# A change to a kernel

A Trainium2 kernel in raw Bass. Each change is traced through the code before it is run; then its result is given, and at the end why.

## The inputs

The reference program's inputs, by name, type and shape:

~~~text
x: float32 [100000, 128]
src: int32 [50000]
dst: int32 [50000]
edge_attr_32: float32 [50000, 32]
edge_type_8: int32 [50000]
L0_gnn_W: float32 [128, 128]
L0_gnn_b: float32 [128]
L1_gnn_weight: float32 [8, 128, 128]
L1_gnn_bias: float32 [128]
L2_gnn_W_enc1: float32 [128, 128]
L2_gnn_b_enc1: float32 [128]
L2_gnn_W_enc2: float32 [128, 64]
L2_gnn_b_enc2: float32 [64]
L2_gnn_W_dec1: float32 [64, 128]
L2_gnn_b_dec1: float32 [128]
L2_gnn_W_dec2: float32 [128, 128]
L2_gnn_b_dec2: float32 [128]
L3_gnn_W_fc: float32 [128, 128]
L3_gnn_W_attn: float32 [1, 288]
~~~

## The kernel

This version passes the check below. Parts that the changes do not touch are left out, as marked.

~~~python
import concourse.bass as bass
from concourse import mybir
from contextlib import ExitStack
F32 = mybir.dt.float32
F16 = mybir.dt.float16
I32 = mybir.dt.int32
ALU = mybir.AluOpType
ACT = mybir.ActivationFunctionType
AX = mybir.AxisListType
N, E, D, H2, DE, R = 100000, 50000, 128, 64, 32, 8
P = 128
EPS = 1e-5
# ... lines 13 to 21 left out
T = 392
LASTP = E // T
LASTN = E - LASTP * T
NPAIR = T // 2
RING = 6
# ... lines 27 to 29 left out
TX = T + 2 * AHEAD
# ... lines 31 to 38 left out
XW1 = P + 4
NCLEAR = NPAIR // 2
NRC = NCLEAR * CW
assert NRC >= NR
def needed(count):
    return not isinstance(count, int) or count > 0
class Count:
    def __init__(self, sem, base):
        self.sem, self.base = sem, base
    def after(self, n):
        return self.base + n
# ... lines 50 to 97 left out
class Pair:
    def __init__(self, r, u):
        while u >= UNROLL:
            r, u = r + 1, u - UNROLL
        while u < 0:
            r, u = r - 1, u + UNROLL
        self.r, self.u = r, u
        self.q = r * UNROLL + u
        self.n = r * (UNROLL // RING) + u // RING
        self.k, self.w = u % RING, u % 2
    def plus(self, d):
        return Pair(self.r, self.u + d)
def pair_loop(eng, *stages):
    most = max(lag for _, lag in stages)
    peeled = max(2, (most + 2 * UNROLL - 1) // UNROLL)
    def at(q):
        for fn, lag in stages:
            if 0 <= q - lag < NPAIR:
                fn(Pair((q - lag) // UNROLL, (q - lag) % UNROLL))
    for q in range(peeled * UNROLL):
        at(q)
    with eng.Fori(peeled, NPAIR // UNROLL) as r:
        for u in range(UNROLL):
            for fn, lag in stages:
                fn(Pair(r, u).plus(-lag) if lag else Pair(r, u))
    for q in range(NPAIR // UNROLL * UNROLL, NPAIR + most):
        at(q)
def uses(k):
    return len(range(k, NPAIR, RING))
def gnn(nc, x, src, dst, ea, et, w_l0, b_l0, w_l1, b_l1, we1, be1, we2, be2, wd1, bd1, wd2, bd2,
        w_fc, w_at, out):
    with ExitStack() as ctx:
        def sb(name, shape, dt=F32):
            return ctx.enter_context(nc.sbuf_tensor(name, shape, dt))
        def dram(name, shape, dt=F32):
            return nc.dram_tensor(name, shape, dt, kind="Internal").ap()
        made = {}
        def phase(family, per, counts, slotted=None, extra={}):
            def count(name, total):
                sem, base = made.get(f"{family}_{name}") or (ctx.enter_context(nc.semaphore(f"{family}_{name}")), 0)
                made[f"{family}_{name}"] = sem, base + total
                return Count(sem, base)
            names = {}
            for n in counts.split():
                name, _, times = n.partition(":")
                names[name] = count(name, per * int(times or 1) + extra.get(name, 0))
            for name, totals in (slotted or {}).items():
                names[name] = [count(f"{name}{i}", n) for i, n in enumerate(totals)]
            return names
        t_src = dram("t_src", (N, D))
        t_xs = dram("t_xs", (NRC, 2 * XW1))
        t_half = t_xs.rearrange("n (h f) -> (n h) f", h=2)
        t_acc = dram("t_acc", (NR, D))
        t_x = dram("t_x", (NR, D))
        t_y = dram("t_y", (N, H2))
        t_yacc = dram("t_yacc", (NRC, H2))
        t_sum = dram("t_sum", (NRC, D))
        t_z = dram("t_z", (T, P, D))
        t_d = dram("t_d", (T, P, D))
# ... lines 157 to 162 stand in the diff
        ioc = sb("ioc", [P, NC], F16)
        iop = sb("iop", [P, P], F16)
        earlier = sb("earlier", [P, 2, 2 * P])
        spare = sb("spare", [P, 2])
        zero = sb("zero", [P, 2 * D])
# ... lines 168 to 191 left out
        typ_f = sb("typ_f", [P, TX])
# ... lines 193 to 197 left out
        dis = [sb("dis_src", [P, NC]), sb("dis_dst", [P, NC])]
        mean_r = sb("mean_r", [P, NC])
        rstd_r = sb("rstd_r", [P, NC])
        ends = sb("ends", [P, 2, RING * 2], I32)
        gidx, didx = (ends[:, i, :].rearrange("p (k c) -> p k c", c=2) for i in range(2))
# ... lines 203 to 209 stand in the diff
        seq = sb("seq", [P, 2, 2, 2 * P])
        junk = sb("junk", [P, 2, 2 * P])
        g = sb("g", [P, RING, 2, D])
        sco = sb("sco", [P, 2, 2, 2])
        est = sb("est", [P, 2, 4, 6])
# ... lines 215 to 222 left out
        xT = sb("xT", [P, 2, 2 * 2 * P])
# ... lines 224 to 226 left out
        KD = K * D
        dense = sb("dense", [P, 15 * KD])
        def area(n):
            return dense[:, n * KD:(n + 1) * KD].rearrange("p (k f) -> p k f", k=K)
# ... lines 231 to 233 left out
        yin = [dense[:, (3 + i) * KD:(3 + i) * KD + K * H2].rearrange("p (k f) -> p k f", k=K) for i in range(3)]
        hb = [sb(f"hb{i}", [P, K, XW1]) for i in range(3)]
# ... lines 236 to 242 left out
        TURN = (1 * 512, 4 * 512)
# ... lines 244 to 246 left out
        zc_view = ps[:, ZC:ZC + KD].rearrange("f (k p) -> f k p", k=K)
# ... lines 248 to 251 left out
        hid_view = ps[:, HC:HC + KD].rearrange("f (k p) -> f k p", k=K)
        dec_view = ps[:, DC:DC + KD].rearrange("p (k f) -> p k f", k=K)
        row = dense[0:1, 13 * KD:13 * KD + 13 * P].rearrange("p (n f) -> p n f", n=13)
# ... lines 255 to 269 left out
        eas = [dense[:, i * EH * DE:(i + 1) * EH * DE].rearrange("p (t d) -> p t d", d=DE) for i in range(4)]
        prod = dense[:, 4 * EH * DE:5 * EH * DE].rearrange("p (t d) -> p t d", d=DE)
        se = sb("se", [P, T])
        xm = dense[:, 0:2 * R * 2 * P].rearrange("p (w r e) -> p w r e", w=2, r=R)
        gn = dense[:, 2 * R * 2 * P:2 * R * 2 * P + RING * 2 * XW1].rearrange("p (k c f) -> p k c f", k=RING, c=2)
# ... lines 275 to 280 stand in the diff
        xs = [dense[:, i * K * W2:(i + 1) * K * W2].rearrange("p (k f) -> p k f", k=K) for i in range(3)]
        x2 = [t[:, :, XW1:XW1 + D] for t in xs]
        h2 = [t[:, :, 0:D] for t in xs]
        ain2 = [dense[:, 3 * K * W2 + i * KD:3 * K * W2 + (i + 1) * KD].rearrange("p (k f) -> p k f", k=K) for i in range(3)]
        YO = 3 * K * W2 + 3 * KD
        yout = [dense[:, YO + i * K * H2:YO + (i + 1) * K * H2].rearrange("p (k f) -> p k f", k=K) for i in range(3)]
        assert YO + 3 * K * H2 <= 12 * KD
        gx = dense[:, 0:RING * 2 * W2].rearrange("p (k c f) -> p k c f", k=RING, c=2)
        scaled2 = dense[:, RING * 2 * W2:RING * 2 * (W2 + D)].rearrange("p (k c f) -> p k c f", k=RING, c=2)
        toty = dense[:, 0:RING * 2 * H2].rearrange("p (k c f) -> p k c f", k=RING, c=2)
        gy = dense[:, RING * 2 * H2:RING * 4 * H2].rearrange("p (k c f) -> p k c f", k=RING, c=2)
        scans = [dense[:, 9 * KD + i * TX:9 * KD + (i + 1) * TX] for i in range(10)]
# ... lines 293 to 306 left out
        carried = sb("carried", [P, 2])
# ... lines 308 to 313 left out
        gs3 = [dense[:, 9 * KD + i * GROUP * H2:9 * KD + (i + 1) * GROUP * H2].rearrange("p (c f) -> p c f", c=GROUP)
               for i in range(SLOTS)]
        gs2 = [t.rearrange("p k c f -> p (k c) f")[:, 0:GROUP, :] for t in (g, tot)] \
            + [xT.rearrange("p w (a f) -> p (w a) f", f=D)]
        below = dense[0:1, 0:(NB + 1) * NGROUP].rearrange("p (b g) -> p b g", b=NB + 1)
        yown = [dense[:, (3 + i) * KD + K * H2:(4 + i) * KD].rearrange("p (k f) -> p k f", k=K) for i in range(3)]
        heads = dense[:, 0:RING * 2 * D].rearrange("p (k c f) -> p k c f", k=RING, c=2)
        fresh = dense[:, RING * 2 * D:2 * RING * 2 * D].rearrange("p (k c f) -> p k c f", k=RING, c=2)
# ... lines 322 to 332 left out
        SP, AC, VE, PE, PO = range(5)
        def rows_of(table, b, p):
            return table[bass.ds(b * BR, p * K), :].rearrange("(p k) f -> p k f", k=K)
        def slots(n):
            return [n * len(range(u, NB + 1, SLOTS)) for u in range(SLOTS)]
        S0 = phase("setup", 1, "ld lde ldk zrow clear zero pad made calc deg hot mm root")
        LN = "copy bn mv var std rs sc "
        A0 = phase("node", NB + 1, LN + "nb h", {"ld": slots(16), "sto": slots(32)})
        EN = "ring kt s cnt mdup sidx mm tot scat:32 "
        GA = {"gath": [32 * len(range(k, NPAIR + AHEAD, RING)) for k in range(RING)]}
        E0 = phase("edge", NPAIR, EN + "hot count", GA, EXTRA)
        C0 = phase("target_degrees", 1, "v close root made shared turned keys kept")
        SW = {"keep": [16 * len(range(k, NPAIR, RING)) for k in range(RING)]}
        GP = {"gath": [32 * len(range(k, NPAIR, RING)) for k in range(RING)]}
        SC = {"scat": [32 * len(range(k, NPAIR, RING)) for k in range(RING)]}
# ... lines 348 to 353 stand in the diff
        E2 = phase("edge", NPAIR, "ring joined bn mv std rs sc nb h", GP)
        R2 = phase("runs", NPAIR, "first second scaled", SW)
        Z2 = phase("last_runs", 1, "made close total last:16")
        GL = {n: [m * len(range(u, NGROUP, SLOTS)) for u in range(SLOTS)] for n, m in (("load", 16), ("scat", 16 * GROUP))}
        G2 = phase("late", NGROUP, "index written2", GL)
        L2 = phase("node", NB + 1, LN + "nb join h sc2 dz scal tr trc mm relu mm2 y",
                   {"ld": slots(16), "lda": slots(16), "sto": slots(16), "stx": slots(16)})
        E3 = phase("edge", NPAIR, "ring", GP)
        R3 = phase("runs", NPAIR, "first second", SW)
        Z3 = phase("last_runs", 1, "made close total last:16")
        G3 = phase("late", NGROUP, "index written3", GL)
        L3 = phase("node", NB + 1, "sc own scal tr trc d1 d1c d2 xb x3",
                   {"ld": slots(16), "lda": slots(32), "sto": slots(16)})
        A3 = phase("node", NPAIR, "ring bn mv std rs nb h tr trc mm z dot e", {"gath": [0] * RING, "sto": [0] * RING})
        AE = phase("attributes", 1, "v", {"ld": [0] * 4})
        M3 = phase("softmax", 1, "v ready pe diff exp")
        B3 = phase("rows", NPAIR, "ring mul run", {"load": [0] * RING})
        R4 = phase("runs", NPAIR, "first second", SC)
        Z4 = phase("last_runs", 1, "made close total last:16")
        def edge_pool(gp, s, table, target, t_out, rows=None):
            def gath(p):
                gp.wait_ge(s["ring"].sem, s["ring"].after(p.q + 1))
                gp.sem_inc(tick, 1)
                for c in range(2):
                    gp.indirect_dma_start(rows[:, p.k, c, :], None, table,
                                          bass.IndirectOffsetOnAxis(ap=gidx[:, p.k, c:c + 1], axis=0)) \
                        .then_inc(s["gath"][p.k].sem, 16)
            if table is not None:
                for q in range(AHEAD):
                    gath(Pair(0, q))
            def body(p):
                if table is not None:
                    gath(p.plus(AHEAD))
# ... lines 387 to 396 left out
            pair_loop(gp, (body, 0))
            if table is not None:
                for q in range(NPAIR, NPAIR + AHEAD):
                    gp.wait_ge(s["gath"][q % RING].sem, s["gath"][q % RING].after(32 * (q // RING + 1)))
            gp.wait_ge(s["scat"].sem, s["scat"].after(32 * NPAIR))
        def edge_vector(v, s, gi, key, more=None, early=None, between=None):
            def ring(p):
                if needed(p.q - RING + 1):
                    v.wait_ge(s["scat"].sem, s["scat"].after((p.q - RING + 1) * 32))
                nc.vector.tensor_scalar(gidx[:, p.k, :], gi[:, bass.ds(p.q * 2, 2)], 1.0, None, ALU.mult)
                if more is not None:
                    more(p)
                nc.vector.tensor_scalar(keyr[:, p.k, :], key[:, bass.ds(p.q * 2, 2)], 1.0, None, ALU.mult) \
                    .then_inc(s["ring"].sem, 1)
            for q in range(AHEAD):
                ring(Pair(0, q))
            if early is not None:
                early(Pair(0, 0))
# ... lines 415 to 441 left out
        def edge_tensor(pe, s, width, ready, rows, ring, prologue=None, ahead=None, between=None, after=None):
# ... lines 443 to 472 left out
        def run_pool(gp, s, ready, target, rows, z, total, per=1):
# ... lines 474 to 489 left out
        def late_pool(gp, s, written, runs, target, rows):
            def load(r, u):
# ... lines 492 to 494 left out
                gp.dma_start(rows[u].rearrange("p c f -> p (c f)"),
                             runs[bass.ds((NGROUP - 1) * GE - (r * SLOTS + u) * GE, GE), :].rearrange("(p c) f -> p (c f)", c=GROUP)) \
                    .then_inc(s["load"][u].sem, 16)
                gp.tensor_copy(gq[:, u, :], keyg[:, bass.ds((NGROUP - 1) * GROUP - (r * SLOTS + u) * GROUP, GROUP)]).then_inc(s["index"].sem, 1)
            def begin(r, u):
                gp.wait_ge(s["index"].sem, s["index"].after(r * SLOTS + u + 1))
                gp.sem_inc(tick, 1)
                gp.wait_ge(s["load"][u].sem, s["load"][u].after(r * 16 + 16))
# ... lines 503 to 556 left out
        def run_close_tensor(pe, s, z, totals, width, joined=share):
            pe.wait_ge(s["second"].sem, s["second"].after(NPAIR))
# ... lines 559 to 572 left out
        def edge_stats(v, s, p, tiles, meanwhile):
            if needed(p.q - 1):
                v.wait_ge(s["nb"].sem, s["nb"].after(p.q - 1))
            for j, t in enumerate(tiles):
                i = nc.vector.bn_stats(est[:, p.w, j, :], t)
            i.then_inc(s["bn"].sem, 1)
            v.wait_ge(s["bn"].sem, s["bn"].after(p.q + 1))
            meanwhile(p)
            for j in range(len(tiles)):
                i = nc.vector.bn_aggr(emv[:, p.w, j, :], est[:, p.w, j, :])
            i.then_inc(s["mv"].sem, 1)
# ... lines 584 to 637 left out
        def ln_sync(sp, s, table):
            def load(r, u, p):
# ... lines 640 to 653 left out
        def ln_vector(v, s, d_src):
            def body(r, u, p):
# ... lines 656 to 660 left out
                nc.vector.tensor_scalar(rstd_r[0:p, bass.ds(b * K, K)], rs[0:p, :], 1.0, None, ALU.mult)
                nc.vector.scalar_tensor_tensor(out=mean_r[0:p, bass.ds(b * K, K)], in0=mv[0:p, :, 0], scalar=-1.0,
# ... lines 663 to 677 left out
        def _(sp):
# ... lines 679 to 687 left out
            sp.dma_start(asb[:, :], w_at[0:1, 0:D].to_broadcast([P, D])).then_inc(S0["ld"].sem, 16)
# ... lines 689 to 691 left out
            for row_t, bias in ((b0b, b_l0), (bd2b, bd2)):
                sp.dma_start(row_t[:, :], bias.rearrange("(a n) -> a n", a=1).to_broadcast([P, D])).then_inc(S0["ld"].sem, 16)
            sp.dma_start(aeb[:, :], w_at[0:1, D:D + DE].to_broadcast([P, DE])).then_inc(S0["ld"].sem, 16)
# ... lines 695 to 708 left out
            def clear_sums(i):
                sp.dma_start(t_xs[i * CW:(i + 1) * CW, 0:XW1].rearrange("(p k) f -> p k f", k=8), zrow) \
                    .then_inc(S0["clear"].sem, 16)
            sp.wait_ge(S0["zrow"].sem, S0["zrow"].after(1))
            for i in range(NCLEAR):
                clear_sums(i)
            for table in (t_acc, out):
                sp.dma_start(table[N:NR, :].rearrange("(p c) f -> p (c f)", c=2), zero[:, :]).then_inc(S0["zero"].sem, 16)
            sp.wait_ge(S0["zero"].sem, S0["zero"].after(16 * 2))
# ... lines 718 to 724 stand in the diff
                for lo, hi in ((0, 112), (112, LASTP)):
                    sp.dma_start(eas[i][lo:hi], ea[lo * T:hi * T, :].rearrange("(p t) d -> p t d", t=T)
                                 [:, i * EH:(i + 1) * EH, :]).then_inc(AE["ld"][i].sem, 16)
                n = min(max(LASTN - i * EH, 0), EH)
                if n:
# ... lines 730 to 747 left out
            def conv0_store(r, u, p):
                b = r * SLOTS + u
                sp.wait_ge(L0["res"].sem, L0["res"].after(b + 1))
                sp.dma_start(t_xs[bass.ds(b * BR, p * K), XW1:2 * XW1].rearrange("(p k) f -> p k f", k=K), hb[u][0:p]) \
# ... lines 752 to 755 left out
            def clear(table, rows, paced):
                def body(p):
                    if p.u % 2 == 0:
                        sp.wait_ge(paced.sem, paced.after(p.q + 1))
                        sp.sem_inc(tock, 1)
                        sp.dma_start(table[bass.ds((p.r * UNROLL + p.u) * (CW // 2), CW), :].rearrange("(p k) f -> p k f", k=8),
# ... lines 762 to 768 stand in the diff
                sp.wait_ge(R2["scaled"].sem, R2["scaled"].after(p.q + 1))
                sp.dma_start(t_run2[0:T * P, :].rearrange("(p t) f -> p t f", t=T)[:, bass.ds(p.q * 2, 2), :],
                             scaled2[:, p.k, :, :]).then_inc(R2["keep"][p.k].sem, 16)
            pair_loop(sp, (clear(t_yacc, zrow[:, :, 0:H2], E2["h"]), 0), (keep_runs2, 1))
            sp.wait_ge(CL["zeroed"].sem, CL["zeroed"].after(32 * NCLEAR))
# ... lines 774 to 788 left out
            def enc_sums(r, u, p):
# ... lines 790 to 793 left out
                groups = sp.value_load(need[0:1, bass.ds(b, 1)], min_val=1, max_val=NGROUP)
                sp.wait_ge(G2["written2"].sem, G2["written2"].after(groups))
                sp.sem_inc(tock, 1)
                sp.dma_start(ain2[u][0:p], rows_of(t_sum, NB - b, p)).then_inc(L2["lda"][u].sem, 16)
# ... lines 798 to 807 left out
            def keep_runs3(p):
                sp.wait_ge(R3["second"].sem, R3["second"].after(p.q + 1))
                sp.dma_start(t_run3[0:T * P, :].rearrange("(p t) f -> p t f", t=T)[:, bass.ds(p.q * 2, 2), :],
                             toty[:, p.k, :, :]).then_inc(R3["keep"][p.k].sem, 16)
            pair_loop(sp, (keep_runs3, 0))
            end_phase(sp, SP)
            def dec_sums(r, u, p):
# ... lines 815 to 819 left out
                groups = sp.value_load(need[0:1, bass.ds(b, 1)], min_val=1, max_val=NGROUP)
# ... lines 821 to 850 left out
            def load_rows(p):
                if needed(p.q - RING + 1):
                    sp.wait_ge(B3["run"].sem, B3["run"].after(p.q - RING + 1))
                sp.dma_start(g[:, p.k, :, :], t_z[bass.ds(p.q * 2, 2), :, :].rearrange("c p f -> p c f")) \
                    .then_inc(B3["load"][p.k].sem, 16)
                sp.dma_start(heads[:, p.k, :, :], t_d[bass.ds(p.q * 2, 2), :, :].rearrange("c p f -> p c f")) \
                    .then_inc(B3["load"][p.k].sem, 16)
# ... lines 858 to 860 left out
        def _(gp):
            gp.memset(zrow, 0.0).then_inc(S0["zrow"].sem, 1)
            for t in hb:
                gp.memset(t[:, :, D:XW1], 0.0)
            gp.memset(ident[:, :], 0.0).then_inc(S0["made"].sem, 1)
# ... lines 866 to 1027 left out
        def _(v):
# ... lines 1029 to 1034 left out
            for f, i32 in ((src_f, src_i), (dst_f, dst_i), (typ_f, typ_i)):
# ... lines 1036 to 1038 left out
            for f, hp, hc in ((src_f, hpar[0], hcol[0]), (dst_f, hpar[1], hcol[1])):
# ... lines 1040 to 1044 left out
                link(nc.vector.scalar_tensor_tensor(out=tb[:, :], in0=ta[:, :], scalar=-float(BR), in1=f[:, 0:T],
                                                    op0=ALU.mult, op1=ALU.add))
                floor_div(hp[:, :], tb[:, :], K)
                link(nc.vector.scalar_tensor_tensor(out=tb[:, :], in0=hp[:, :], scalar=-float(K), in1=tb[:, :],
                                                    op0=ALU.mult, op1=ALU.add))
                link(nc.vector.scalar_tensor_tensor(out=hc[:, :], in0=ta[:, :], scalar=float(K), in1=tb[:, :],
                                                    op0=ALU.mult, op1=ALU.add))
            def hot(pair):
                for c in range(2):
# ... lines 1054 to 1057 left out
                    nc.vector.tensor_scalar(oneh_p[:, slot, :], iop[:, :], hpar[0][:, bass.ds(t, 1)], None, ALU.is_equal)
                    nc.vector.tensor_scalar(oneh_c[:, slot, :], ioc[:, :], hcol[0][:, bass.ds(t, 1)], None, ALU.is_equal) \
                        .then_inc(S0["hot"].sem, 1)
            pair_loop(v, (hot, 0))
            v.wait_ge(S0["mm"].sem, S0["mm"].after(T + 1))
            for j in range(2):
                lo = j * NC // 2
                link(nc.vector.tensor_scalar(dis[0][:, lo:lo + NC // 2], ps[:, j * 512:j * 512 + NC // 2],
                                             1.0, None, ALU.add))
# ... lines 1067 to 1072 stand in the diff
            ln_vector(v, A0, dis[0])
            end_phase(v, VE)
            def target_hot(pair):
                if needed(pair.q - 1):
                    v.wait_ge(E0["count"].sem, E0["count"].after(pair.q - 1))
                for c in range(2):
                    t, slot = pair.q * 2 + c, pair.w * 2 + c
                    nc.vector.tensor_scalar(oneh_p[:, slot, :], iop[:, :], hpar[1][:, bass.ds(t, 1)], None, ALU.is_equal)
                    i = nc.vector.tensor_scalar(oneh_c[:, slot, :], ioc[:, :], hcol[1][:, bass.ds(t, 1)], None, ALU.is_equal)
                i.then_inc(E0["hot"].sem, 1)
            def attributes(i):
                n = min(max(LASTN - i * EH, 0), EH)
                v.wait_ge(AE["ld"][i].sem, AE["ld"][i].after(48 if n else 32))
                nc.vector.tensor_tensor(prod[0:LASTP], eas[i][0:LASTP], aeb[0:LASTP, :].rearrange("p (a d) -> p a d", a=1)
                                        .to_broadcast([LASTP, EH, DE]), ALU.mult).then_inc(AE["v"].sem, 1)
# ... lines 1088 to 1090 left out
                if n:
                    nc.vector.tensor_tensor(prod[96:P, 0:n], eas[i][96:P, 0:n], aeb[96:P, :]
                                            .rearrange("p (a d) -> p a d", a=1).to_broadcast([P - 96, n, DE]), ALU.mult) \
# ... lines 1094 to 1103 left out
            def keys_late():
# ... lines 1105 to 1109 left out
                chain(vec.scalar_tensor_tensor(out=ta[:, T - 1:T], in0=nextf[:, 1:2], scalar=float(2 * NR),
                                               in1=dst_f[:, T - 1:T], op0=ALU.mult, op1=ALU.add))
                vec.tensor_scalar(keyi[:, :], ta[:, :], 1.0, None, ALU.mult).then_inc(C0["keys"].sem, 1)
                chain(vec.tensor_scalar(tb[:, :], ta[:, :], float(2 * NR), float(2 * T * P), ALU.is_ge, ALU.mult))
                chain(vec.tensor_tensor(tb[:, :], tb[:, :], tcv[:, :], ALU.add))
                vec.tensor_reduce(nextf[:, 2:3], tb[:, :], AX.X, ALU.min)
                chain(vec.tensor_scalar(nextf[:, 3:4], spare[:, 0:1], float(T * P - N), None, ALU.add))
                vec.tensor_tensor(firsti[:, 0:1], nextf[:, 2:3], nextf[:, 3:4], ALU.min)
            def needs():
                vec = nc.vector
                chain(vec.tensor_copy(lastf[:, :], lastd[:, :, 1]))
                chain(vec.tensor_tensor(below, lastf.rearrange("p (a g) -> p a g", a=1).to_broadcast([1, NB + 1, NGROUP]),
                                        limits.rearrange("p (b a) -> p b a", a=1).to_broadcast([1, NB + 1, NGROUP]),
# ... lines 1123 to 1127 left out
            def e0_between(pair):
                target_hot(pair)
                if isinstance(pair.q, int) and pair.q == 0:
# ... lines 1131 to 1157 left out
            nc.vector.tensor_tensor_reduce(out=junk[:, 0, 0:P], in0=share[:, :], in1=earlier[:, 0, 0:P], scale=1.0,
# ... lines 1159 to 1178 left out
            def conv0_slot(r, u, p):
# ... lines 1180 to 1182 left out
                for slot, kept in ((sc, rstd_r), (nbi, mean_r)):
                    i = nc.vector.tensor_scalar(slot[0:p, u, :], kept[0:p, bass.ds(b * K, K)], 1.0, None, ALU.mult)
                i.then_inc(L0["sc"].sem, 1)
            def conv0_rest(r, u, p):
# ... lines 1187 to 1189 left out
                nc.vector.tensor_scalar(dz[0:p, u, :], dis[0][0:p, bass.ds(b * K, K)], 1.0, None, ALU.mult) \
                    .then_inc(L0["dz"].sem, 1)
                nc.vector.tensor_scalar(hb[u][0:p, :, D], dis[1][0:p, bass.ds(b * K, K)], 1.0, None, ALU.mult)
# ... lines 1193 to 1206 left out
            chain(nc.vector.tensor_copy(carried[:, 0:1], ps[:, 7 * 512:7 * 512 + 1]))
            chain(nc.vector.tensor_tensor_scan(tb[:, :], ta[:, :], hcol[0][:, :], carried[:, 0:1], ALU.mult, ALU.add))
# ... lines 1209 to 1212 left out
            nc.vector.tensor_tensor_reduce(out=ta[:, :], in0=tb[:, :], in1=normd[:, :], scale=1.0, scalar=0.0,
                                           op0=ALU.mult, op1=ALU.add, accum_out=carried[:, 1:2])
            node_loop(v, (conv0_slot, 0), (conv0_rest, 1))
            end_phase(v, VE)
            nc.vector.memset(zrow, 0.0).then_inc(CL["zrow"].sem, 1)
# ... lines 1218 to 1228 stand in the diff
            def mask(p):
# ... lines 1230 to 1237 stand in the diff
                v.wait_ge(E1["back"].sem, E1["back"].after(p.q + 1))
                run_sums(v, R1, p, tot1, *[ps[:, BACK[p.w] + c * P:BACK[p.w] + (c + 1) * P] for c in range(2)], 2)
            nc.vector.memset(tot1[:, :, :, D:XW1], 0.0)
            nc.vector.memset(last1[:, D:XW1], 0.0)
            run_start(v, Z1, tot1)
            pair_loop(v, (e1_stats, 3), (e1_scales, 4), (mask, 6), (e1_sums, 8), (e1_ring, 0))
            run_close_vector(v, Z1, last1[:, 0:D], D)
            end_phase(v, VE)
            def e2_ring(p):
                if needed(p.q - RING + 1):
                    v.wait_ge(R2["second"].sem, R2["second"].after(p.q - RING + 1))
                nc.vector.tensor_scalar(gidx[:, p.k, :], src_i[:, bass.ds(p.q * 2, 2)], 1.0, None, ALU.mult) \
                    .then_inc(E2["ring"].sem, 1)
            def e2_meanwhile(p):
                nc.vector.tensor_scalar(enorm[:, p.w, :], gx[:, p.k, :, XW1 + D], 1.0, None, ALU.mult)
            def e2_stats(p):
                v.wait_ge(E2["gath"][p.k].sem, E2["gath"][p.k].after(p.n * 32 + 32))
                nc.vector.tensor_tensor(g[:, p.k, :, :], gx[:, p.k, :, 0:D], gx[:, p.k, :, XW1:XW1 + D], ALU.add) \
                    .then_inc(E2["joined"].sem, 1)
                v.wait_ge(E2["joined"].sem, E2["joined"].after(p.q + 1))
                edge_stats(v, E2, p, [g[:, p.k, c, :] for c in range(2)], e2_meanwhile)
# ... lines 1259 to 1268 left out
            pair_loop(v, (e2_ring, 0), (e2_stats, 3), (e2_scales, 4), (e2_sums, 5))
            v.wait_ge(Z2["close"].sem, Z2["close"].after(1))
            nc.vector.tensor_scalar(msg[:, 0, 0, :], ps[:, SUMS:SUMS + D], carried[:, 1:2], None, ALU.mult) \
# ... lines 1272 to 1297 left out
            def norm_of(u, p, width, slot=dsl):
                return slot[0:p, u, :].rearrange("p (k a) -> p k a", a=1).to_broadcast([p, K, width])
            def enc_y(r, u, p):
                b = r * SLOTS + u
                nc.vector.tensor_scalar(dz[0:p, u, :], dis[1][0:p, bass.ds((NB - b) * K, K)], 1.0, None, ALU.mult) \
# ... lines 1303 to 1323 left out
            def dec_scale(r, u, p):
# ... lines 1325 to 1331 left out
                nc.vector.tensor_tensor(yin[u][0:p], yin[u][0:p], dz[0:p, u, :].rearrange("p (k a) -> p k a", a=1)
                                        .to_broadcast([p, K, H2]), ALU.mult).then_inc(L3["scal"].sem, 1)
            def dec_bias(r, u, p):
                v.wait_ge(L3["ld"][u].sem, L3["ld"][u].after(r * 16 + 16))
                nc.vector.tensor_tensor(xin[u][0:p], xin[u][0:p], bd2b[0:p, :].rearrange("p (a f) -> p a f", a=1)
                                        .to_broadcast([p, K, D]), ALU.add).then_inc(L3["xb"].sem, 1)
# ... lines 1338 to 1350 left out
            def score_ring(p):
                lo = p.u % RING * 2
                nc.vector.tensor_scalar(ends[:, :, lo:lo + 6], ends_i[:, :, bass.ds(p.q * 2, 6)], 1.0, None, ALU.mult) \
                    .then_inc(A3["ring"].sem, 1)
            score_ring(Pair(0, 0))
            def meanwhile(p):
                if needed(p.q - 3):
                    score(p.plus(-4))
                if p.u % 3 == 0 and not (isinstance(p.q, int) and p.q + 3 >= NPAIR):
                    score_ring(p.plus(3))
            def scores(p):
# ... lines 1362 to 1364 left out
                for n, (rows, other) in enumerate(((tot, asb), (fresh, vdb))):
                    i = nc.vector.tensor_tensor(junk[:, :, n * D:(n + 1) * D], rows[:, p.k, :, :],
                                                other[:, :].rearrange("p (a f) -> p a f", a=1).to_broadcast([P, 2, D]),
                                                ALU.mult)
                i.then_inc(A3["dot"].sem, 1)
                if isinstance(p.q, int) and p.q >= NPAIR - 4:
                    score(p)
            def score(p):
                v.wait_ge(A3["dot"].sem, A3["dot"].after(p.q + 1))
                nc.vector.tensor_reduce(e_[:, bass.ds(p.q * 2, 2)], junk[:, :, :], AX.X, ALU.add) \
                    .then_inc(A3["e"].sem, 1)
            def score_stats(p):
                v.wait_ge(A3["gath"][p.k].sem, A3["gath"][p.k].after(p.n * 64 + 64))
                edge_stats(v, A3, p, [t[:, p.k, c, :] for t in (g, gd) for c in range(2)],
# ... lines 1379 to 1382 left out
            pair_loop(v, (scores, 4), (score_stats, 0), (score_scales, 1))
# ... lines 1384 to 1387 left out
            def alpha_ring(p):
                if needed(p.q - RING + 1):
                    v.wait_ge(B3["mul"].sem, B3["mul"].after(p.q - RING + 1))
                nc.vector.tensor_scalar(alr[:, p.k, :], alpha[:, bass.ds(p.q * 2, 2)], 1.0, None, ALU.mult) \
                    .then_inc(B3["ring"].sem, 1)
            for q in range(AHEAD):
                alpha_ring(Pair(0, q))
            def b3_sums(p):
                alpha_ring(p.plus(AHEAD))
                v.wait_ge(B3["mul"].sem, B3["mul"].after(p.q + 1))
                run_sums(v, R4, p, tot, msg[:, p.w, 0, :], msg[:, p.w, 1, :])
                v.wait_ge(B3["load"][p.k].sem, B3["load"][p.k].after(p.n * 32 + 32))
# ... lines 1400 to 1402 left out
            pair_loop(v, (b3_sums, 0))
            run_close_vector(v, Z4, msg[:, 0, 0, :], D)
            end_phase(v, VE)
        @block.tensor
        def _(pe):
            pe.wait_ge(S0["made"].sem, S0["made"].after(5))
            pe.wait_ge(S0["ld"].sem, S0["ld"].after(16 * NLD))
            nc.tensor.transpose(ps[:, 2048:2048 + D], wn[:, :], ident[:, :])
# ... lines 1411 to 1416 stand in the diff
                                         oneh_c[:, slot, j * NC // 2:(j + 1) * NC // 2], start=first, stop=False)
                return i
            def close_counts(o):
                for j in range(2):
                    i = nc.tensor.matmul(ps[:, o + j * 512:o + j * 512 + NC // 2], zero16[:, :],
                                         oneh_c[:, 0, j * NC // 2:(j + 1) * NC // 2], start=False, stop=True)
                return i
            def count(p):
                for c in range(2):
                    t = p.q * 2 + c
                    pe.wait_ge(S0["hot"].sem, S0["hot"].after(t + 1))
                    counts(p.w * 2 + c, 0, isinstance(t, int) and t == 0).then_inc(S0["mm"].sem, 1)
            pair_loop(pe, (count, 0))
# ... lines 1430 to 1432 left out
            def target_count(p):
                pe.wait_ge(E0["hot"].sem, E0["hot"].after(p.q + 1))
                for c in range(2):
                    i = counts(p.w * 2 + c, CNT, isinstance(p.q, int) and p.q == 0 and c == 0)
# ... lines 1437 to 1439 left out
            nc.tensor.transpose(ps[:, P:2 * P], dst_f[:, 0:1].to_broadcast([P, P]), ident[:, :])
            nc.tensor.transpose(ps[:, 0:P], dst_f[:, T - 1:T].to_broadcast([P, P]), ident[:, :]) \
                .then_inc(C0["turned"].sem, 1)
            end_phase(pe, PE)
            def conv0_turn(r, u, p):
# ... lines 1445 to 1448 left out
                for k in range(K):
                    i = nc.tensor.transpose(ps[:, k * P:k * P + p], ain[u][0:p, k, :], ident[0:p, 0:p])
# ... lines 1451 to 1462 left out
            node_loop(pe, (conv0_turn, 0), (conv0_mm, 1))
            end_phase(pe, PE)
            def turn(p):
                pe.wait_ge(E1["h"].sem, E1["h"].after(p.q + 1))
                if needed(p.q - 1):
# ... lines 1468 to 1477 stand in the diff
                if needed(p.q - 1):
                    pe.wait_ge(E1["relu"].sem, E1["relu"].after(p.q - 1))
                o = XW + p.w * 512
                for k in range(R):
                    i = nc.tensor.matmul(ps[:, o:o + 2 * P], w1[:, k, :], xm[:, p.w, k, :], start=(k == 0),
                                         stop=(k == R - 1))
                i.then_inc(E1["xw"].sem, 1)
            def turn_back(p):
                pe.wait_ge(E1["relu"].sem, E1["relu"].after(p.q + 1))
                if needed(p.q - 1):
                    pe.wait_ge(R1["second"].sem, R1["second"].after(p.q - 1))
                for c in range(2):
                    o = BACK[p.w] + c * P
                    i = nc.tensor.transpose(ps[:, o:o + P], msg[:, p.w, c, :], ident[:, :])
                i.then_inc(E1["back"].sem, 1)
            pair_loop(pe, (turn, 0), (products, 1), (turn_back, 2))
# ... lines 1494 to 1499 left out
            def enc_turn(r, u, p):
# ... lines 1501 to 1504 left out
                for k in range(K):
                    i = nc.tensor.transpose(ps[:, k * P:k * P + p], ain2[u][0:p, k, :], ident[0:p, 0:p])
# ... lines 1507 to 1528 left out
            def dec_turn(r, u, p):
# ... lines 1530 to 1533 left out
                for j in range(K // 2):
                    i = nc.tensor.transpose(ps[:, j * P:j * P + p], yin[u][0:p, 2 * j:2 * j + 2, :]
                                            .rearrange("p k f -> p (k f)"), ident[0:p, 0:p])
# ... lines 1537 to 1559 left out
            def z_turn(p):
# ... lines 1561 to 1563 left out
                for c in range(2):
                    o = p.w * 512 + c * P
                    i = nc.tensor.transpose(ps[:, o:o + P], g[:, p.k, c, :], ident[:, :])
                i.then_inc(A3["tr"].sem, 1)
            def z_mm(p):
# ... lines 1569 to 1571 left out
                for c in range(2):
                    o = SUMS + p.w * 512 + c * P
                    i = nc.tensor.matmul(ps[:, o:o + P], xT[:, p.w, c * P:(c + 1) * P], wft[:, :], start=True, stop=True)
                i.then_inc(A3["mm"].sem, 1)
            pair_loop(pe, (z_turn, 0), (z_mm, 0))
            end_phase(pe, PE)
            for n, kind in enumerate(TURNS):
                pe.wait_ge(M3["ready"].sem, M3["ready"].after(n + 1))
                if kind == "row":
                    nc.tensor.transpose(ps[0:1, 0:P], col[:, n:n + 1], ident[:, :]).then_inc(M3["pe"].sem, 1)
                else:
                    nc.tensor.transpose(ps[:, 0:1], names["turned"], ident[0:1, 0:1]).then_inc(M3["pe"].sem, 1)
# ... lines 1584 to 1587 left out
        def _(a):
# ... lines 1589 to 1595 left out
            pair_loop(a, (e0_sums, 0))
# ... lines 1597 to 1599 left out
            def turned(signal, b, p, out_t, n, ready, free, func=ACT.Copy, bias=0.0):
# ... lines 1601 to 1617 left out
            def e1_root(p):
                edge_root(a, E1, p, 2)
            def e1_h(p):
                edge_relu(a, E1, p, [(gn[:, p.k, c, 0:D], gn[:, p.k, c, 0:D]) for c in range(2)], ers)
            def turned_out(p):
# ... lines 1623 to 1629 stand in the diff
                    a.wait_ge(E1["back"].sem, E1["back"].after(p.q - 1))
                a.wait_ge(E1["xw"].sem, E1["xw"].after(p.q + 1))
                nc.scalar.activation(msg[:, p.w, :, :], pair_of(XW + p.w * 512), ACT.Relu, bias=b1c[:, :]) \
                    .then_inc(E1["relu"].sem, 1)
            pair_loop(a, (e1_root, 0), (e1_h, 1), (turned_out, 2), (e1_relu, 4))
# ... lines 1635 to 1639 left out
            def e2_scaled(p):
# ... lines 1641 to 1643 left out
                for c in range(2):
                    i = nc.scalar.activation(scaled2[:, p.k, c, :], tot[:, p.k, c, :], ACT.Copy,
                                             scale=normd[:, bass.ds(p.q * 2 + c, 1)])
                i.then_inc(R2["scaled"].sem, 1)
            pair_loop(a, (e2_root, 0), (e2_body, 1), (e2_scaled, 3))
# ... lines 1649 to 1681 left out
            def z_turned(p):
# ... lines 1683 to 1685 left out
                nc.scalar.activation(xT[:, p.w, 0:2 * P], ps[:, p.w * 512:p.w * 512 + 2 * P], ACT.Copy) \
                    .then_inc(A3["trc"].sem, 1)
            def z_out(p):
# ... lines 1689 to 1692 left out
                nc.scalar.activation(tot[:, p.k, :, :], pair_of(SUMS + p.w * 512), ACT.Copy).then_inc(A3["z"].sem, 1)
# ... lines 1694 to 1705 left out
            def weigh(p):
# ... lines 1707 to 1709 left out
                a.wait_ge(B3["load"][p.k].sem, B3["load"][p.k].after(p.n * 32 + 32))
# ... lines 1711 to 1733 left out
~~~

## The check

Each version is built for the chip and then run in the instruction-level simulator with its race detector on. The run must end, and the outputs must be finite and agree with the reference within bounds. A version can fail by a data race, a semaphore race, a deadlock, NaN or inf, wrong values, a read of memory that it has not written, or a refusal by the build. The simulator fills memory that was never written with NaN and refuses most reads of bytes that still belong to an earlier tile. The race detector takes semaphore waits and drains, with what follows from them, as order. Queue order serves between TensorE's matmuls and transposes, except in the row-tile case below; on another engine it does not order a compute instruction's write after an earlier compute instruction's read, whatever the distance. It also counts as data races, when nothing orders them, two engines on one PSUM bank and 32-partition quadrant, reads included; two matmuls from different row tiles of one tiling mode into one bank and quadrant; and two Pool instructions in which different Q7 cores both read or both write the same 16 partitions, the cores being counted from each operand's start partition. A wait on an engine's compute instruction covers its earlier compute instructions. Most reads of SBUF or PSUM bytes last written under another tensor's name are refused, padding included.

## Change 1, to the kernel above

~~~diff
--- before.py
+++ after.py
@@ -157,6 +157,7 @@
         t_run2 = dram("t_run2", (T * P + P, D))
         t_run3 = dram("t_run3", (T * P + P, H2))
         t_key = dram("t_key", (T * P,), I32)
+        t_typ = dram("t_typ", (T, P))
         ps = ctx.enter_context(nc.psum_tensor("ps", [P, 4096], F32))
         ident = sb("ident", [P, P])
         ones = sb("ones", [P, P])
@@ -203,7 +204,6 @@
         sidx = sb("sidx", [P, RING, 2], I32)
         keyr = sb("keyr", [P, RING, 2])
         keyd = sb("keyd", [P, RING, 2])
-        typr = sb("typr", [P, RING, 2])
         alr = sb("alr", [P, RING, 2])
         cnt = sb("cnt", [P, 2, 2])
         mdup = sb("mdup", [P, 2, 2])
@@ -275,6 +275,10 @@
         EG = 2 * R * 2 * P + RING * 2 * XW1
         tot1 = dense[:, EG:EG + RING * 2 * XW1].rearrange("p (k c f) -> p k c f", k=RING, c=2)
         last1 = dense[:, EG + RING * 2 * XW1:EG + (RING * 2 + 1) * XW1]
+        TY = EG + (RING * 2 + 1) * XW1
+        tyrow = dense[:, TY:TY + RING * 2 * P].rearrange("p (k e) -> p k e", k=RING)
+        assert TY + RING * 2 * P <= 13 * KD
+        TQ = T // 4
         gd = dense[:, 0:RING * 2 * D].rearrange("p (k c f) -> p k c f", k=RING, c=2)
         zrow = dense[:, 13 * KD:13 * KD + 8 * XW1].rearrange("p (k f) -> p k f", k=8)
         W2 = 2 * XW1
@@ -348,6 +352,7 @@
         L0 = phase("node", NB + 1, "dz h tr trc mm z xh res sc",
                    {"ld": slots(16), "lda": slots(16), "sto": slots(16)})
         E1 = phase("edge", NPAIR, "ring bn mv std rs nb h tx txc masked xw relu back", GP)
+        TY1 = phase("rows", NPAIR, "", {"load": [16 * len(range(k, NPAIR, RING)) for k in range(RING)]})
         R1 = phase("runs", NPAIR, "first second", SC)
         CL = phase("clear", 1, "zrow zeroed")
         Z1 = phase("last_runs", 1, "made close total last:16")
@@ -718,7 +723,10 @@
             sp.wait_ge(S0["ld"].sem, S0["ld"].after(16 * NLD))
             sp.wait_ge(S0["lde"].sem, S0["lde"].after(16 * 6))
             end_phase(sp, SP)
+            sp.dma_start(t_typ.rearrange("(j t) p -> t j p", j=4), junk[0:TQ, :, :].rearrange("t a (b p) -> t (a b) p", b=2)) \
+                .then_inc(S0["zero"].sem, 16)
             ln_sync(sp, A0, x)
+            sp.wait_ge(S0["zero"].sem, S0["zero"].after(16 * 3))
             sp.wait_ge(S0["clear"].sem, S0["clear"].after(16 * NCLEAR))
             end_phase(sp, SP)
             for i in range(4):
@@ -762,7 +770,12 @@
                                      rows).then_inc(CL["zeroed"].sem, 16)
                 return body
             sp.wait_ge(CL["zrow"].sem, CL["zrow"].after(1))
-            pair_loop(sp, (clear(t_sum, zrow[:, :, 0:D], E1["masked"]), 0))
+            def types(p):
+                if needed(p.q - RING + 1):
+                    sp.wait_ge(E1["masked"].sem, E1["masked"].after(p.q - RING + 1))
+                sp.dma_start(tyrow[:, p.k, :], t_typ[bass.ds(p.q * 2, 2), :].rearrange("(a t) p -> a (t p)", a=1)
+                             .to_broadcast([P, 2 * P])).then_inc(TY1["load"][p.k].sem, 16)
+            pair_loop(sp, (types, 0), (clear(t_sum, zrow[:, :, 0:D], E1["masked"]), RING))
             sp.wait_ge(CL["zeroed"].sem, CL["zeroed"].after(16 * NCLEAR))
             end_phase(sp, SP)
             def keep_runs2(p):
@@ -1067,6 +1080,7 @@
             nc.vector.tensor_copy(w0t[:, :], ps[:, 2048:2048 + D])
             nc.vector.tensor_copy(wft[:, :], ps[:, 2048 + D:2048 + 2 * D])
             nc.vector.tensor_copy(vdb[:, :], ps[:, 2048 + 2 * D:2048 + 3 * D])
+            nc.vector.tensor_copy(junk[0:TQ, :, :], ps[0:TQ, 2560:2560 + 4 * P].rearrange("t (a e) -> t a e", a=2))
             v.wait_ge(S0["root"].sem, S0["root"].after(1))
             link(nc.vector.reciprocal(dis[0][:, :], dis[0][:, :]))
             end_phase(v, VE)
@@ -1218,11 +1232,11 @@
             def e1_ring(p):
                 nc.vector.tensor_scalar(gidx[:, p.k, :], src_i[:, bass.ds(p.q * 2, 2)], 2.0, 1.0, ALU.mult, ALU.add) \
                     .then_inc(E1["ring"].sem, 1)
-            def e1_types(p):
-                nc.vector.tensor_scalar(typr[:, p.k, :], typ_f[:, bass.ds(p.q * 2, 2)], 1.0, None, ALU.mult)
+            def e1_pause(p):
+                nc.vector.memset(carried[:, 0:1], 0.0)
             def e1_stats(p):
                 v.wait_ge(E1["gath"][p.k].sem, E1["gath"][p.k].after(p.n * 32 + 32))
-                edge_stats(v, E1, p, [gn[:, p.k, c, 0:D] for c in range(2)], e1_types)
+                edge_stats(v, E1, p, [gn[:, p.k, c, 0:D] for c in range(2)], e1_pause)
             def e1_scales(p):
                 edge_scales(v, E1, p, 2)
                 edge_bias(E1, p, 2, ers)
@@ -1230,8 +1244,9 @@
                 if needed(p.q - 1):
                     v.wait_ge(E1["xw"].sem, E1["xw"].after(p.q - 1))
                 v.wait_ge(E1["txc"].sem, E1["txc"].after(p.q + 1))
+                v.wait_ge(TY1["load"][p.k].sem, TY1["load"][p.k].after(p.n * 16 + 16))
                 for k in range(R):
-                    i = nc.vector.scalar_tensor_tensor(out=xm[:, p.w, k, :], in0=xT[:, p.w, 2 * P:4 * P], scalar=float(k),
+                    i = nc.vector.scalar_tensor_tensor(out=xm[:, p.w, k, :], in0=tyrow[:, p.k, :], scalar=float(k),
                                                        in1=xT[:, p.w, 0:2 * P], op0=ALU.is_equal, op1=ALU.mult)
                 i.then_inc(E1["masked"].sem, 1)
             def e1_sums(p):
@@ -1411,6 +1426,8 @@
             nc.tensor.transpose(ps[:, 2048 + D:2048 + 2 * D], wfn[:, :], ident[:, :])
             nc.tensor.matmul(ps[:, 2048 + 2 * D:2048 + 3 * D], acol[:, :].to_broadcast([D, P]), wfn[:, :],
                              start=True, stop=True)
+            for j in range(4):
+                nc.tensor.transpose(ps[0:TQ, 2560 + j * P:2560 + (j + 1) * P], typ_f[:, j * TQ:(j + 1) * TQ], ident[:, :])
             def counts(slot, o, first):
                 for j in range(2):
                     i = nc.tensor.matmul(ps[:, o + j * 512:o + j * 512 + NC // 2], oneh_p[:, slot, :],
@@ -1468,10 +1485,7 @@
                     pe.wait_ge(E1["txc"].sem, E1["txc"].after(p.q - 1))
                 for c in range(2):
                     o = TURN[p.w] + c * P
-                    nc.tensor.transpose(ps[:, o:o + P], gn[:, p.k, c, 0:D], ident[:, :])
-                for c in range(2):
-                    o = TURN[p.w] + (2 + c) * P
-                    i = nc.tensor.transpose(ps[:, o:o + P], typr[:, p.k, c:c + 1].to_broadcast([P, P]), ident[:, :])
+                    i = nc.tensor.transpose(ps[:, o:o + P], gn[:, p.k, c, 0:D], ident[:, :])
                 i.then_inc(E1["tx"].sem, 1)
             def products(p):
                 pe.wait_ge(E1["masked"].sem, E1["masked"].after(p.q + 1))
@@ -1623,7 +1637,7 @@
                 if needed(p.q - 1):
                     a.wait_ge(E1["masked"].sem, E1["masked"].after(p.q - 1))
                 a.wait_ge(E1["tx"].sem, E1["tx"].after(p.q + 1))
-                nc.scalar.activation(xT[:, p.w, :], ps[:, TURN[p.w]:TURN[p.w] + 4 * P], ACT.Copy) \
+                nc.scalar.activation(xT[:, p.w, 0:2 * P], ps[:, TURN[p.w]:TURN[p.w] + 2 * P], ACT.Copy) \
                     .then_inc(E1["txc"].sem, 1)
             def e1_relu(p):
                 if needed(p.q - 1):
~~~

### Trace

1. The diff, hunk by hunk.
- `t_typ`: DRAM, (392, 128), F32.
- `typr` removed from SBUF.
- `tyrow`: view of `dense` from `TY`, 6 slots of 256 floats; `TQ` = 98.
- `TY1`: phase in family `rows`, six `load` semaphores.
- SP after the setup `end_phase`: DMA `junk[0:TQ]` to `t_typ`, on `S0["zero"]`, with a wait for 16*3 after `ln_sync`.
- SP edge phase: new stage `types`; `clear` gets lag RING.
- Vector setup: copy of `ps[0:98, 2560:3072]` (bank 5) into `junk`.
- Vector edge phase: `e1_types` becomes `e1_pause`, a memset of `carried[:, 0:1]`; `mask` gains a load wait and reads `tyrow`.
- PE setup: four transposes of `typ_f` into bank 5. PE `turn`: the two type transposes go.
- Scalar `turned_out`: 2*P columns instead of 4*P.

2. Space. `XW1` = 132. `EG` = 4096 + 1584 = 5680; `TY` = 5680 + 13*132 = 7396; the end is 7396 + 1536 = 8932 floats. `zrow` takes 8*132 = 1056 floats from 13*KD inside 15*KD, so KD is at least 528; with D = 128 and KD = K*D that is K of at least 5, and 13*KD is at least 8320. `earlier` lines do not print K. NC and BR point to K = 8 (`zrow` with k=8, `K // 2` pairs), KD = 1024, so 8932 < 9216 = 9*KD. The scans are clear of it too.

3. Layout through DRAM. Transpose j reads `typ_f[:, j*98:(j+1)*98]`, [128, 98], and writes `ps[0:98, 2560 + j*128 ...]`, [98, 128]. The copy keeps column j*128 + p at partition t. The DMA sends this to row j*98 + t, column p, so `t_typ[tile, edge partition]` holds the type. For j = 3, t = 97 the row is 391. `types` reads rows 2q and 2q+1 as 256 values, which matches xT's order of c*P + p. The values are right if `typ_f` is complete.

4. Bank 5 in setup. `counts` at o = 0 writes banks 0 and 1; the weight transposes use 2048 to 2432 in bank 4. Columns 2560 to 3071 are a whole bank of their own. The vector copy follows `v.wait_ge(S0["mm"].sem, S0["mm"].after(T + 1))`, and the transposes precede all counted matmuls on PE, whose matmuls complete in order. The read of bank 5 is ordered. VectorE reads one PSUM operand and writes SBUF, which is legal.

5. The source of the new transposes. Who writes `typ_f`, and what does PE wait for? The writer is in the vector program: `for f, i32 in ((src_f, src_i), (dst_f, dst_i), (typ_f, typ_i))`, a conversion on VectorE from the loaded integers. The PE program begins:
`pe.wait_ge(S0["made"].sem, S0["made"].after(5))`
`pe.wait_ge(S0["ld"].sem, S0["ld"].after(16 * NLD))`
Then come two transposes, the `acol` matmul and the four new transposes, with no line between. The first wait on work derived from the edges is `pe.wait_ge(S0["hot"].sem, S0["hot"].after(t + 1))` in `count`, after the new transposes.

6. Could `ld` cover it? `ld` counts DMAs of weights and biases (`asb`, `b0b`, `aeb`). A separate count exists: `sp.wait_ge(S0["lde"].sem, S0["lde"].after(16 * 6))`. Six DMAs fit three edge arrays in two parts each, as `LASTP` = 127 full partitions and a remainder of 216. PE never waits for `lde` here. Even if it did, the conversion is a VectorE instruction, and a DMA count says nothing of it.

7. Could `made` cover it? The printed increment is on GPSIMD: `gp.memset(ident[:, :], 0.0).then_inc(S0["made"].sem, 1)`. The other four are left out. The constants PE and VectorE need (`ident`, `iop`, `ioc`, `zero16`) suit that count, while vector setup arithmetic goes through `link`. The vector lines 1036 to 1038 are not printed, so a `made` increment there cannot be excluded outright, but before this change PE had no use for `typ_f` in setup. Its only PE use was `typr`, several phases later. No printed line orders the VectorE write of `typ_f` before the PE read. The first trip: PE is free once weights and constants are ready; VectorE has to wait for the edges and do conversions in series, `typ_f` third.

8. What does the read meet? Without an order, it can meet NaN fill. The conflict on SBUF between a PE read and a VectorE write is there on every schedule.

9. `junk` after setup. VectorE writes it before its `end_phase`, and SP reads it after its own. SP waits for 48 on `zero` before the next `end_phase`; printed later writes of `junk` are after that. Whether `ln_vector` touches `junk` is in left-out lines. `t_typ` is complete before any `types` read.

10. `types` pacing. q = 0 to 5 issue at once; q = 6 waits for `masked` 1, the last reader of slot 0; q = 100 waits for 95, the reader of tile 94 in slot 4; q = 195 waits for 190. `mask` of pair q waits for 16*(n+1) on slot k: q = 6 needs 32 on slot 0. Two DMAs on one slot's semaphore are never in flight together. `clear` at lag 6 waits for `masked` q-5, the same value `types` has just met, so no cycle appears. Its last call comes at q = 201 for pair 195, and it skips odd `u`, so NCLEAR = 98 clears stay.

11. `TY1` totals are 16 per use, 33 uses for slots 0 to 3 and 32 for 4 and 5; `B3` then takes its base from `made`. That closes.

12. `e1_pause`. Repeated memsets of `carried[:, 0:1]` are on one engine, and the next pair's `bn` wait covers the previous memset. Later code reads `carried[:, 1:2]`, which is untouched. The scan that read column 0 is before an `end_phase`.

13. `turn` and `turned_out`. Both shrink to 256 columns; `mask` reads only `xT[..., 0:2 * P]`. The `tx`, `txc` and `masked` waits remain. No new gap.

14. Weighing. The layout, slots and counts hold. The four setup transposes read `typ_f` with nothing printed to order them after VectorE's conversion. The race exists on every schedule; NaN from an early read is its consequence and depends on timing. The forecast is a data race on `typ_f` between TensorE and VectorE, with the unseen `made` increments as the remaining doubt.

Verdict before the run: it fails with a data race (chance of passing: 23 in 100).

### Result

The version passed the check. It also gave the right result on a Trainium2 chip.

## Why change 1 passed

A near version failed with a data race:

~~~text
RaceCondition: Single-core race (core 0)
WRITE(dense) without proper synchronization with prior op READ(dense) which is PE instruction #4341, but this WRITE is only synchronized with PE instructions through #4340. The current op is SDMA packets on SWDGE queue 0 (qPoolDynamic) engines 0,1,2,3,4,5,6,7,8,9,10,11,12,13,14,15 (#802 on engine 0).
Prior Instruction I-11914 :  PE Matmult wait:S[edge_h]>=1 out=[dt.float32@ps_set+512:[[4096, 128], [1, 128]]] in=[dt.float32@ident_set:[[128, 128], [1, 128]], dt.float32@dense_set+4096:[[19200, 128], [1, 128]]] start_tensor_calc=True stop_tensor_calc=True is_transpose=True tile_size=(128, 128) tile_position=(0, 0) 
[cut]
~~~

From that version to this one:

~~~diff
--- before.py
+++ after.py
@@ -1233,10 +1233,9 @@
                 nc.vector.tensor_scalar(gidx[:, p.k, :], src_i[:, bass.ds(p.q * 2, 2)], 2.0, 1.0, ALU.mult, ALU.add) \
                     .then_inc(E1["ring"].sem, 1)
-            def e1_next(p):
-                if not (isinstance(p.q, int) and p.q + 3 >= NPAIR):
-                    e1_ring(p.plus(3))
+            def e1_pause(p):
+                nc.vector.memset(carried[:, 0:1], 0.0)
             def e1_stats(p):
                 v.wait_ge(E1["gath"][p.k].sem, E1["gath"][p.k].after(p.n * 32 + 32))
-                edge_stats(v, E1, p, [gn[:, p.k, c, 0:D] for c in range(2)], e1_next)
+                edge_stats(v, E1, p, [gn[:, p.k, c, 0:D] for c in range(2)], e1_pause)
             def e1_scales(p):
                 edge_scales(v, E1, p, 2)
@@ -1257,7 +1256,5 @@
             nc.vector.memset(last1[:, D:XW1], 0.0)
             run_start(v, Z1, tot1)
-            for q in range(3):
-                e1_ring(Pair(0, q))
-            pair_loop(v, (e1_stats, 3), (e1_scales, 4), (mask, 6), (e1_sums, 8))
+            pair_loop(v, (e1_stats, 3), (e1_scales, 4), (mask, 6), (e1_sums, 8), (e1_ring, 0))
             run_close_vector(v, Z1, last1[:, 0:D], D)
             end_phase(v, VE)
~~~

The easiest place to break is the reuse of a `gn` slot. The gather of pair 6 writes slot 0, which PE `turn` read for pair 0, and the pool starts a gather on the `ring` count.

`pair_loop` runs `(mask, 6)` before `(e1_ring, 0)`. At q = 6, `mask` of pair 0 first waits for `E1["txc"]` to reach 1. The scalar `turned_out` gave that count after waiting for `E1["tx"]`, which sits on the last `gn` transpose of the pair. Ring 6 therefore follows both PE reads.

In the near version `e1_next` calls `e1_ring(p.plus(3))` inside the stats of pair 3, ahead of `mask` of pair 0. The message fits: the transpose waits `S[edge_h]>=1`, writes `ps_set+512` (`TURN[0]`) and reads `dense_set+4096`, the start of `gn` (2*8*2*128). The writer is a qPoolDynamic DMA, likely the gather of pair 6. Order reached only PE #4340; the read is #4341.

That the refill needs a wait covering the earlier PE read comes from the checker's rules; the slot arithmetic comes from the code. `types` has its own wait on `masked`, and `mask` waits for `TY1["load"]`, so `tyrow` is ordered both ways. The kernel also gave the right result on a chip. The near version on a chip: not run.

The trace in hindsight. The forecast was wrong. Steps 8 and 14 turned an open question into a race, and step 5 called the `hot` wait the first on work derived from the edges, which the unprinted `made` increments leave open. Step 7 quoted one `made` increment and admitted four unprinted ones, yet step 8 called the conflict present "on every schedule". PE does wait with `pe.wait_ge(S0["made"].sem, S0["made"].after(5))` before the transposes of `typ_f`. The clean run shows that the read is ordered; the printed lines do not show by which increment, though `made` is the likely carrier. The supportable finding was "not decided here".

No step visited the `gn` slot. Step 13 said that waits remain without following `txc` through `mask` to `(e1_ring, 0)`; the stage order in `pair_loop` and the `txc` wait in `mask` would have shown the slot closed.

Step 2 took K = 8 and KD = 1024 without proof. The message's row step of 19200 equals 15*KD, so KD is 1280 and K is 10. `TY` ends at 8932, still below 9*KD = 11520. Step 10 says "tile 94" for pair 94.

To carry over. When work is moved into or out of a hook between pipeline stages, follow the count that lets a DMA refill a slot back to the last reader of that slot, and check that the wait covering this reader is issued before the increment.
